# A change to a kernel

A Trainium2 kernel in Tile. Each change is traced through the code before it is run; then its result is given, and at the end why.

## The inputs

From the reference program:

~~~python
kernel_name = 'mk_conv_seq_d2_conv_nchw256_6d8f5b'
~~~

The reference program's inputs, by name, type and shape:

~~~text
x: float32 [4, 256, 64, 64]
L0_conv_wq: float32 [32, 256]
L0_conv_bq: float32 [32]
L0_conv_wk: float32 [32, 256]
L0_conv_bk: float32 [32]
L0_conv_wv: float32 [256, 256]
L0_conv_bv: float32 [256]
L0_conv_gamma: float32 [1]
L1_conv_gn1_w: float32 [256]
L1_conv_gn1_b: float32 [256]
L1_conv_f_w: float32 [96, 256]
L1_conv_f_b: float32 [96]
L1_conv_v_w: float32 [96, 256]
L1_conv_v_b: float32 [96]
L1_conv_proj_w: float32 [256, 96]
L1_conv_proj_b: float32 [256]
L1_conv_sim_alpha: float32 []
L1_conv_sim_beta: float32 []
L1_conv_ls1: float32 [256]
L1_conv_gn2_w: float32 [256]
L1_conv_gn2_b: float32 [256]
L1_conv_mlp_w1: float32 [1024, 256]
L1_conv_mlp_b1: float32 [1024]
L1_conv_mlp_w2: float32 [256, 1024]
L1_conv_mlp_b2: float32 [256]
L1_conv_ls2: float32 [256]
L1_conv_dw_w: float32 [256]
L1_conv_dw_g: float32 [256]
L1_conv_dw_b: float32 [256]
L1_conv_dw_m: float32 [256]
L1_conv_dw_v: float32 [256]
L1_conv_pw_w: float32 [256, 256]
L1_conv_pw_g: float32 [256]
L1_conv_pw_b: float32 [256]
L1_conv_pw_m: float32 [256]
L1_conv_pw_v: float32 [256]
~~~

## The kernel

This version passes the check below. Parts that the changes do not touch are left out, as marked.

~~~python
from contextlib import ExitStack
import concourse.bass as bass
import concourse.tile as tile
from concourse import mybir
from concourse.masks import make_identity
from concourse._compat import with_exitstack
F32 = mybir.dt.float32
F32R = mybir.dt.float32r
AF = mybir.ActivationFunctionType
ALU = mybir.AluOpType
AX = mybir.AxisListType
P = 128
B, C, H, W = 4, 256, 64, 64
N = H * W
KC = C // P
NB = 512
NBLK = N // NB
XT = 1024
D = 32
HEADS, HD = 4, 24
ED = HEADS * HD
HID = 4 * C
GN_EPS = 1e-5
BN_EPS = 1e-3
L2_EPS = 1e-12
RG, GRP = 4, N // NB
LEAD, SLOTS = 11, 10
SEVEN = 7
QW = NB // 2
B21, B11, B12, B22 = range(4)
PAIR = slice(B11, B12 + 1), slice(B21, B22 + 1, 3)
PC = [
    "gn1_w", "gn1_b", "gn2_w", "gn2_b", "ls1", "proj_b", "ls2", "mlp_b2",
    "dw_w", "dw_g", "dw_b", "dw_m", "dw_v", "pw_g", "pw_b", "pw_m", "pw_v",
# ... lines 35 to 57 left out
):
    nc = tc.nc
    PSUM = bass.MemoryType.PSUM
    const = ctx.enter_context(tc.tile_pool(name="const", bufs=1))
    big = ctx.enter_context(tc.tile_pool(name="big", bufs=1))
    spool = ctx.enter_context(tc.tile_pool(name="spool", bufs=3 + SLOTS))
    swap = ctx.enter_context(tc.tile_pool(name="swap", bufs=1))
    work = ctx.enter_context(tc.tile_pool(name="work", bufs=2))
    small = ctx.enter_context(tc.tile_pool(name="small", bufs=2))
    ps_s = ctx.enter_context(tc.tile_pool(name="ps_s", bufs=2, space=PSUM))
    ps_a = ctx.enter_context(tc.tile_pool(name="ps_a", bufs=1, space=PSUM))
    ps_m = ctx.enter_context(tc.tile_pool(name="ps_m", bufs=2, space=PSUM))
    dram = ctx.enter_context(tc.tile_pool(name="dram", bufs=2, space=bass.MemoryType.DRAM))
# ... lines 71 to 83 left out
    def loaded(name, ap, shape):
        t = const.tile(shape, F32, name=name)
        behind.append(lambda: nc.sync.dma_start(out=t, in_=ap))
# ... lines 87 to 91 left out
    wv_s = const.tile([P, KC, C], F32, name="wv_s")
    nc.sync.dma_start(out=wv_s, in_=wv.rearrange("(k p) m -> p k m", p=P))
    bqk_s = const.tile([P, 2], F32, name="bqk_s")
    xs0.append(load_x(0, 1, nc.scalar))
    for r in range(RG):
# ... lines 97 to 99 left out
    gbv = loaded("gbv", bv.rearrange("(k p) -> p k", p=P), [P, KC])
# ... lines 101 to 106 left out
    behind.append(
# ... lines 108 to 113 left out
    def load_mix(b):
        own_w["mix"] = swap.tile([P, KC, 2, 2 * ED + 32], F32, tag="mix", name=f"mix_{b}")
        for f in range(2):
            nc.sync.dma_start(
                out=own_w["mix"][:, :, f, 16 : 16 + 2 * ED],
                in_=wfv.rearrange("(k p) m -> p k m", p=P),
            )
    fvb = const.tile([P, 2 * ED], F32, name="fvb")
    wproj_s = const.tile([ED + 1, C], F32, name="wproj_s")
    ipb = PC.index("proj_b")
    def load_rest():
        load_mix("first")
        nc.sync.dma_start(out=fvb[:, ED:], in_=v_b.partition_broadcast(P))
# ... lines 127 to 132 left out
    wpw_s = loaded("wpw_s", wpw.rearrange("(k p) m -> p k m", p=P), [P, KC, C])
# ... lines 134 to 141 left out
    nc.vector.tensor_tensor(left, ident, avg, ALU.subtract)
# ... lines 143 to 145 left out
    def par(name, k=None):
        i = PC.index(name)
        return pc_s[:, :, i] if k is None else pc_s[:, k, i : i + 1]
# ... lines 149 to 151 left out
    def rsqrt(dst, src, eps, meanwhile=lambda: None):
        nc.vector.tensor_scalar(dst, src, eps, None, ALU.add)
        nc.scalar.activation(dst, dst, AF.Sqrt)
        meanwhile()
        nc.vector.reciprocal(dst, dst)
    dw_d = const.tile([P, KC], F32, name="dw_d")
    dw_e = const.tile([P, KC], F32, name="dw_e")
    pw_s = const.tile([P, KC], F32, name="pw_s")
    pw_e = const.tile([P, KC], F32, name="pw_e")
    lsb1 = const.tile([P, KC], F32, name="lsb1")
    ab = const.tile([P, 2], F32, name="ab")
    wf_t = const.tile([ED, C], F32, name="wf_t")
    fb_w = pv_s[:ED, PV["f_b"] : PV["f_b"] + 1].to_broadcast([ED, P])
    def load_mlp(b):
        w1_s = own_w["w1"] = swap.tile([P, KC, HID], F32, tag="w1", name=f"w1_{b}")
        w2_s = own_w["w2"] = swap.tile([P, HID // P, C], F32, tag="w2", name=f"w2_{b}")
        nc.sync.dma_start(out=w1_s, in_=w1.rearrange("(k p) m -> p k m", p=P))
        nc.sync.dma_start(out=w2_s, in_=w2.rearrange("(k p) m -> p k m", p=P))
        own_w["q"] = [
            w1_s[:, k, h * HID // 2 : (h + 1) * HID // 2] for k in range(KC) for h in range(2)
        ]
    def turn_mlp():
# ... lines 174 to 185 stand in the diff
        nc.vector.tensor_tensor(dw_d, dw_d, par("dw_w"), ALU.mult)
        nc.vector.tensor_tensor(lsb1, par("ls2"), par("mlp_b2"), ALU.mult)
        nc.vector.tensor_tensor(lsb1, lsb1, dw_d, ALU.mult)
# ... lines 189 to 202 stand in the diff
    def group_norm(b, which, stats, fill, between=lambda: None, meanwhile=lambda: None):
        nm = f"{which}_{b}"
        mv = small.tile([P, 2], F32, tag="mv", name=f"mv_{nm}")
        nc.vector.bn_aggr(mv, stats.rearrange("p i s -> p (i s)"))
        ps1 = ps_a.tile([P, NB], F32, tag="a0", name=f"gnm_{nm}")
        nc.tensor.matmul(ps1[:, 0:1], left, mv[:, 0:1], start=True, stop=True)
        nc.tensor.matmul(ps1[:, 1:2], avg, mv[:, 0:1], start=True, stop=True)
# ... lines 210 to 220 left out
        rsqrt(rstd, ps2[:, 0:1], GN_EPS, meanwhile)
# ... lines 222 to 224 left out
        nc.vector.tensor_scalar(ga, par(f"{which}_w"), rstd, None, ALU.mult)
        nc.vector.scalar_tensor_tensor(gb, ga, dv[:, 1:2], par(f"{which}_b"), ALU.mult, ALU.add)
        return ga, gb
    def block(tiles, k, nb):
        o = (nb % 2) * NB
        return tiles[nb // 2][:, k, o : o + NB]
    class Parts:
        pass
    def attention(b, xs, ys):
        own = {}
        stats = small.tile([P, 2 * NBLK, 6], F32, tag="stats", name=f"st1_{b}")
        cells = small.tile([P, KC, NBLK, 4], F32, tag="cells", name=f"cells_{b}")
        qs, ks, slots, mxs, accs, tops, rdens, ts = {}, {}, {}, {}, {}, {}, {}, {}
        def projected(which, i, ps):
            col = 1 if which == "k" else 0
            for k in range(KC):
                for r in range(RG):
# ... lines 242 to 248 left out
        def halves_of(which, i, hi, lo, ps, dma=nc.sync):
            col = 1 if which == "k" else 0
            if which not in own:
                own[which] = dram.tile([NBLK // RG, P, 4, NB], F32, tag=which, name=f"{which}_{b}")
            bias = bqk_s[:, col : col + 1]
            nc.scalar.activation(hi, ps, AF.Identity, bias=bias)
            nc.vector.scalar_tensor_tensor(
                lo, ps, bias, hi.bitcast(F32), ALU.add, ALU.subtract
            )
            rows = own[which][i]
# ... lines 259 to 261 left out
        def stacked(which, nb):
            i, r = divmod(nb, RG)
            return own[which][i, r * D : (r + 1) * D].rearrange("d c n -> (d c) n")
        def staged(name, which, dma=nc.sync):
            st = spool.tile([P, 4, NB], F32R, tag="s", name=f"st_{b}_{name}")
            ps = ps_s.tile([P, 2, NB], F32, tag="s", name=f"pr_{b}_{name}")
# ... lines 268 to 271 left out
        def halved(which, i):
            ps = ps_m.tile([P, NB], F32, tag="m", name=f"{which}p_{b}_{i}")
            parts = [
# ... lines 275 to 278 left out
            halves_of(which, i, *parts, ps)
        vps = {}
        def v_half(i):
            if i == 0:
                own["v"] = big.tile([P, N // P, C], F32, tag="v", name=f"v_{b}")
            if i % 2 == 0:
                vps[0] = ps_m.tile([P, 2, C], F32, tag="m", name=f"vp_{b}_{i // 2}")
# ... lines 286 to 294 left out
            if i % 2:
                nc.scalar.copy(own["v"][:, i - 1 : i + 1, :], vps[0])
# ... lines 297 to 302 left out
        def k_unit(u):
            g = u % GRP
            ks[u] = big.tile([P, NB], F32R, tag="k", bufs=2, name=f"k_{b}_{u}")
            nc.sync.dma_start(out=ks[u].bitcast(F32), in_=stacked("k", g))
        def begun(u):
            nb, g = divmod(u, GRP)
            if u + 1 < units:
# ... lines 310 to 313 left out
            slots[u] = pool.tile([P, 4, 2, QW], F32, tag=tag, name=f"s_{b}_{u}")
            if g == 0:
                tops[nb] = work.tile([P, 2, NB], F32, tag="top", bufs=1, name=f"top_{b}_{nb}")
        def products(u, h):
            sc = ps_s.tile([P, 2, NB], F32, tag="s", name=f"sc_{b}_{u}_{h}")
            k_s = ks[u]
            for r in range(2):
                nc.tensor.matmul(
                    sc[:, r, :],
                    k_s[:, (2 * h + r) * P : (2 * h + r + 1) * P],
                    qs[u // GRP],
                    start=True,
                    stop=True,
                )
            return sc
        def tiles(t):
# ... lines 330 to 335 stand in the diff
                begun(u)
            sc = products(u, h)
# ... lines 338 to 347 stand in the diff
                for h in range(2):
                    half(u, h)()
                return
            begun(u)
            nb, g = divmod(u, GRP)
            s, top = slots[u], tops[nb]
            scs = [products(u, h) for h in range(2)]
            kept(u, 0, scs[0])
            hooks.append(lambda: kept(u, 1, scs[1]))
            def tile_of(h, i):
                return s[:, PAIR[h], i]
            def top_of(i):
                return top[:, i].rearrange("p (h n) -> p h n", h=2)
            for h in range(1 if g == 0 else 0, 2):
                for i in range(2):
                    later.append(
                        lambda h=h, i=i: nc.vector.tensor_tensor(
                            top_of(i), tile_of(0, i) if g == 0 else top_of(i), tile_of(h, i), ALU.max
                        )
                    )
        def fold(nb):
            top = tops[nb]
            nc.vector.tensor_tensor(top[:, 0], top[:, 0], top[:, 1], ALU.max)
        def across(nb, tag="w2"):
            top = tops.pop(nb)
            tp = ps_m.tile([P, 4, P], F32, tag="m", name=f"tt_{b}_{nb}")
            for j in range(4):
                nc.tensor.transpose(tp[:, j, :], top[:, 0, j * P : (j + 1) * P], ident)
# ... lines 376 to 385 left out
        def spare():
            if "few" not in own:
                own["few"] = swap.tile([P, 7, P], F32, tag="mix", name=f"few_{b}")
                nc.gpsimd.memset(own["few"][:, :3], 0.0)
            return own["few"]
        def reduced(src, flipped, low, op, copy=nc.vector.tensor_copy):
# ... lines 392 to 397 left out
            for r in range(4):
                copy(four[:, r], low[r * D : (r + 1) * D, :16])
            yield
            one = low[:D, 3 * D : 4 * D]
            nc.vector.tensor_reduce(
                one[:, :16], low[:D, D : D + 64].rearrange("p (r c) -> p c r", r=4), AX.X, op
            )
            yield one
        def rows(one, low, dst, name):
            nc.vector.transpose(low[:D, :D], one)
            everywhere(dst, low[:16, :D], name)
        def highest(nb):
            top = tops.pop(nb)
            low = spare()[:, nb % 2]
            steps = reduced(top[:, 0], top[:, 1], low, ALU.max, nc.scalar.copy)
            next(steps)
            yield
            next(steps)
            yield
            one = next(steps)
            mb = work.tile([P, NB], F32, tag="w2", bufs=1, name=f"mr_{b}_{nb}")
            rows(one, low, mb, f"mx_{b}_{nb}")
            yield mb
        def known(mb):
            nc.scalar.copy(own["hold"][:, 0], mb)
        def spread(nb, dg):
            own["hold"] = ps_s.tile([P, 2, NB], F32, tag="s", name=f"hold_{b}")
            nc.tensor.matmul(
                own["hold"][:, 0], ones, dg.rearrange("p j n -> p (j n)"), start=True, stop=True
            )
        def exps(u):
            s = slots[u]
            mb = own["hold"][:, 0].rearrange("p (h n) -> p h n", h=2).unsqueeze(2)
            for j in range(2):
                sh = s[:, PAIR[j]]
                nc.vector.tensor_tensor(sh, sh, mb.to_broadcast([P, 2, 2, QW]), ALU.subtract)
            if u % GRP < SEVEN:
                b12 = own["hold"][:, 1].rearrange("p (r n) -> p r n", r=2)
                nc.scalar.activation(b12, s[:, B12], AF.Exp)
                nc.scalar.activation(s[:, B11], s[:, B11], AF.Exp)
            else:
                nc.scalar.activation(s[:, PAIR[0]], s[:, PAIR[0]], AF.Exp)
            nc.scalar.activation(s[:, PAIR[1]], s[:, PAIR[1]], AF.Exp)
        def plus(out, x, y, op=ALU.add):
            nc.gpsimd.tensor_tensor(out, x, y, op)
        def factors(u):
            nb, g = divmod(u, GRP)
            s = slots[u]
            if g == 0:
                accs[nb] = work.tile([P, 2, 2, QW], F32, tag="acc", bufs=1, name=f"acc_{b}_{nb}")
            one, both = accs[nb][:, 0], accs[nb][:, 1]
            if g >= SEVEN:
# ... lines 450 to 456 stand in the diff
            t4s[u] = work.tile([P, 2, QW], F32, tag="t4", bufs=1, name=f"t4_{b}_{u}")
            nc.vector.tensor_tensor(
                t31[u], s[:, B11 : B22 + 1 : 2], b12.to_broadcast([P, 2, 2, QW]), ALU.add
            )
            plus(s[:, B12], t31[u][:, 1], s[:, B11])
            plus(t4s[u], s[:, B12], s[:, B21])
            if g == 0:
                plus(both, s[:, B12], s[:, B21])
            else:
                plus(one, t31[u - 1][:, 1] if g == 1 else one, t31[u][:, 1])
                plus(both, both, t4s[u])
        def left(g):
            v = own["v"][:, RG * g : RG * (g + 1)].rearrange("p (j r) (h n) -> p j h r n", j=2, h=2)
            return v[:, 0, 0], v[:, 1, 0], v[:, 0, 1], v[:, 1, 1]
        def sums(g):
            if "sums" not in own:
                own["sums"] = [
                    spool.tile([P, GRP, 2, P], F32, tag="s", name=f"sum{j}_{b}") for j in range(3)
                ]
            a11, a12, a21, a22 = left(g)
            s2, s3, s4 = (t[:, g] for t in own["sums"])
            return [
                lambda: plus(s3, a21, a11, ALU.subtract),
                lambda: plus(a21, a22, a21, ALU.subtract),
                lambda: plus(s2, a21, a11),
                lambda: plus(s4, a12, s2, ALU.subtract),
            ]
        def weigh(u, av, part):
            g, s = u % GRP, slots[u]
            if g >= SEVEN:
                c = part // 2
                for t in (0, 1) if part % 2 == 0 else (2, 3):
                    apart = c == 1 and g == SEVEN and t == 0
                    for h in (slice(0, 1), slice(1, 2)) if apart else (slice(0, 2),):
                        nc.tensor.matmul(
                            av[2 + c].rearrange("p (h n) -> p h n", h=2)[:, h],
                            own["v"][:, RG * g + t, c * P : (c + 1) * P],
                            s[:, PAIR[t // 2], t % 2][:, h],
                            start=False,
                            stop=(g == GRP - 1 and t == RG - 1),
# ... lines 497 to 499 left out
            s2, s3, s4 = (t[:, g] for t in own["sums"])
# ... lines 501 to 509 left out
            for i in ((1, 5), (7, 2), (6, 4), (3,))[part]:
                bank, half_, a, t = terms[i]
                for r in range(2):
                    nc.tensor.matmul(
                        av[bank][:, half_ * QW : (half_ + 1) * QW],
                        a[:, r],
                        t[:, r],
                        start=(g == 0 and r == 0 and i in (1, 7, 2, 4)),
                        stop=(g == SEVEN - 1 and r == 1 and i in (5, 6)),
                    )
        def gather(nb):
            acc = accs.pop(nb)
# ... lines 522 to 537 stand in the diff
                ((t[:, ::3], av[2].rearrange("p (h n) -> p h n", h=2), ALU.add),),
                (
                    (t[:, 1], av[3][:, :QW], ALU.subtract),
                    (t[:, 2], av[3][:, QW:], ALU.add),
                ),
            )[c]:
                nc.vector.scalar_tensor_tensor(dst, src, pvc("gamma"), dst, ALU.mult, op)
        def total(nb):
# ... lines 546 to 548 left out
            steps = reduced(rdens[nb], flipped, low, ALU.add, nc.scalar.copy)
            next(steps)
            yield
            next(steps)
            yield
            one = next(steps)
            nc.vector.reciprocal(one[:, :16], one[:, :16])
            rows(one, low, rdens[nb], f"rd_{b}_{nb}")
# ... lines 557 to 560 left out
        def leave(nb):
            t = ts[nb].rearrange("p (h k) n -> p h k n", h=2)
            nc.gpsimd.tensor_tensor(t, t, over(nb), ALU.mult)
            if "t" not in own:
                own["t"] = dram.tile([NBLK // 2, P, KC, 2, NB], F32, tag="t", name=f"att_{b}")
        def sent(nb):
            t = ts.pop(nb)
            for k in range(KC):
                nc.sync.dma_start(out=own["t"][nb // 2][:, k, nb % 2], in_=rows_of(t, k))
        def rows_of(t, k):
            return t[:, ::3] if k == 0 else t[:, 1:3]
        def load(i):
            ys.append(load_x(b, i))
        def shift(i):
            for k in range(KC):
                nc.scalar.activation(
                    ys[i][:, k], ys[i][:, k], AF.Identity, bias=gbv[:, k : k + 1]
                )
        def back(i):
# ... lines 580 to 592 stand in the diff
        def pooled(nb):
            o = (nb % 2) * NB
            nc.vector.tensor_reduce(
                cells[:, :, nb, :],
                ys[nb // 2][:, :, o : o + NB].rearrange("p k (h a w) -> p k a h w", h=8, a=4),
                AX.XY,
                ALU.add,
            )
        units = NBLK * GRP
        dgs, t31, t4s = {}, {}, {}
        def alone():
            table(AF.Identity)
            for i in range(3):
                v_pair(i)
            staged("first", (("k", 0), ("q", 0)))
# ... lines 608 to 612 left out
            for g in range(4):
                for f in sums(g):
                    f()
            for u in range(GRP):
                if u == 0:
                    staged("second", (("k", 1), ("q", 1)))
                hooks, maxima = [], []
                score(u, hooks, maxima)
# ... lines 621 to 637 stand in the diff
            spread(0, dgs["dg"])
# ... lines 639 to 650 stand in the diff
                todo.append(half(p, h))
                if h and p % GRP == GRP - 1:
                    todo.append(lambda nb=p // GRP: fold(nb))
# ... lines 654 to 673 stand in the diff
                        f()
            for u in range(units):
                nb, g = divmod(u, GRP)
                more = nb + 1 < NBLK
                ripe = more and g == (5 if nb else 6)
                if g == 0:
                    done, av = av, [
                        pool.tile([P, NB], F32, tag=tag, name=f"av{c}_{b}_{nb}")
                        for c, (pool, tag) in enumerate(
                            ((ps_a, "a0"), (ps_a, "a1"), (ps_m, "m"), (ps_m, "m"))
                        )
                    ]
# ... lines 686 to 695 stand in the diff
                    f()
                if nb and g == 0:
                    complete(nb - 1, done, 1)
                elif nb and g == 1:
                    den = total(nb - 1)
                    next(den)
                elif nb and g == 2:
                    next(den)
# ... lines 704 to 736 stand in the diff
            table(AF.Sqrt)
            two = ps_s.tile([P, 2, NB], F32, tag="s", name=f"den_{b}_{nb}")
            den, inv = two[:, 0], two[:, 1]
            for j in range(4):
                nc.tensor.matmul(
                    den[j * D : (j + 1) * D, :P],
                    ones[:, :D],
# ... lines 744 to 747 left out
            complete(nb, av, 1)
            fill(2)
            rec = work.tile([P, P], F32, tag="top", bufs=1, name=f"rec_{b}_{nb}")
# ... lines 751 to 759 left out
            nc.scalar.copy(rdens[nb], inv)
            fill(6)
            t = ts[nb].rearrange("p (h k) n -> p h k n", h=2)
            nc.vector.tensor_tensor(t, t, over(nb), ALU.mult)
            add_one(nb)
            seen(nb)
            return stats, cells, lambda: pooled(nb)
        parts = Parts()
# ... lines 768 to 774 stand in the diff
            (20, lambda: halved("k", 1)),
            (14, lambda: halved("q", 0)),
            (13, lambda: halved("k", 0)),
        ):
            parts.projections[i:i] = [f]
        return parts
    h64_q = h64[:ED].rearrange("p (q h m) -> p q h m", q=4, h=HEADS)
    def cluster(b, ys, stats, cells, rest, fill, gelu, nxt, maxima, turn):
# ... lines 783 to 789 left out
        def norm(nb):
            xns[nb] = xn = work.tile(
                [P, KC, NB], F32, tag=("t", "acc")[nb % 2], bufs=1, name=f"xn1_{b}_{nb}"
            )
            for k in range(KC):
                dst = xn[:, k, :].rearrange("p (f h w) -> p f h w", f=2, h=8)
                src = block(ys, k, nb).rearrange("p (h f w) -> p f h w", h=8, f=2)
# ... lines 797 to 824 left out
        scr = work.tile([P, 2 * NB], F32, tag="top", bufs=1, name=f"scr_{b}")
        bests = [scr[:, f * 64 : (f + 1) * 64] for f in range(2)]
        rc, crn = scr[:, P : P + 64], scr[:, P + 64 : 2 * P]
        sums = scr[:, 2 * P : 2 * P + ED]
# ... lines 829 to 843 left out
        for k in range(KC):
            nc.tensor.matmul(
                wc[:, k, :], wf_t[:, k * P : (k + 1) * P], cbd[:ED, 0], start=True, stop=True
            )
        nc.tensor.matmul(wc[:, 2, :], fb_w, cbd[:ED, 0], start=True, stop=True)
        rsqrt(crn, lens[:, :64], L2_EPS)
# ... lines 850 to 877 left out
        def similar(f):
            sg = sgs[f]
            rsqrt(prns[f], prns[f], L2_EPS, lambda: table(AF.Gelu_apprx_tanh))
            nc.vector.tensor_tensor(quad(sg), quad(sg), over_m(prns[f]), ALU.mult)
            nc.scalar.activation(sg, sg, AF.Tanh, scale=ab[:, 0:1], bias=ab[:, 1:2])
            if f == 0:
                gelu(0)
                table(AF.Sqrt)
# ... lines 886 to 909 left out
        def heads(nb):
            fh, o = nb // 4, nb % 4
            f = vf[nb // 2][:, nb % 2, :, :ED]
            (nc.gpsimd if nb < NBLK - 1 else nc.vector).tensor_tensor(f, f, f, ALU.mult)
# ... lines 914 to 919 left out
        for nb in range(NBLK):
            fh, o = nb // 4, nb % 4
            if 1 < nb + 1 < NBLK:
# ... lines 923 to 925 left out
            xn = xns.pop(nb)
            ps = ps_s.tile([P, 2, 2, C], F32, tag="s", name=f"fv_{b}_{nb}")
# ... lines 928 to 1019 left out
        g_s = work.tile([P, C], F32, tag="acc", bufs=1, name=f"g_{b}")
# ... lines 1021 to 1024 left out
        def seen(hb, c):
            for q in range(4):
                nc.vector.bn_stats(stats2[:, 4 * q + 2 * hb + c, :], pieces[hb, c, q])
# ... lines 1028 to 1084 left out
    def late_block(b, y, gab):
        nb = NBLK - 1
        ob = out[b].rearrange("(k p) h w -> p k (h w)", p=P)
        held = {}
        def begin():
            held["x"] = spool.tile([P, 2, KC, NB], F32, tag="s", name=f"xl_{b}")
            held["y"] = spool.tile([P, 2, KC, NB], F32, tag="s", name=f"yl_{b}")
            for k in range(KC):
                nc.gpsimd.tensor_copy(held["y"][:, 0, k], y[k])
                nc.scalar.activation(
                    held["x"][:, 0, k],
                    y[k],
                    AF.Identity,
                    scale=gab[:, k : k + 1],
                    bias=gab[:, KC + k : KC + k + 1],
                )
            x = held["x"]
            nc.gpsimd.tensor_tensor(x[:, 1, 0], x[:, 0, 0], x[:, 0, 1], ALU.subtract)
        def hidden(j):
            return held["h", j // 4][:, j % 4]
        def first(j, k):
            if k == 0:
                if j % 4 == 0:
                    held["h", j // 4] = spool.tile([P, 4, NB], F32, tag="s", name=f"hl_{b}_{j}")
                held["p"] = ps_m.tile([P, NB], F32, tag="m", name=f"hlp_{b}_{j}")
# ... lines 1110 to 1122 left out
        def second(j, c):
            if j == 0:
                held["a", c] = ps_m.tile([P, NB], F32, tag="m", name=f"mol_{b}_{c}")
# ... lines 1126 to 1146 left out
        def last(c, k):
            if k == 0:
                held["p"] = ps_m.tile([P, NB], F32, tag="m", name=f"pwl_{b}_{c}")
            x = held["x"]
            nc.tensor.matmul(
                held["p"],
                pw_q[2 * k + c],
                held["y"][:, 1, 0] if k and c else x[:, 1, k],
                start=(k == 0),
                stop=(k == KC - 1),
            )
            if k:
                nc.scalar.activation(
                    x[:, 0, c],
                    held["p"],
                    AF.Relu,
                    scale=pw_s[:, c : c + 1],
                    bias=pw_e[:, c : c + 1],
                )
                nc.sync.dma_start(out=ob[:, c, nb * NB : (nb + 1) * NB], in_=x[:, 0, c])
# ... lines 1167 to 1184 left out
    def mlp(b, ys, stats2, fill, nxt, blocks, turned, maxima):
# ... lines 1186 to 1205 left out
        def norm(nb, eng):
# ... lines 1207 to 1216 left out
            def parts():
# ... lines 1218 to 1229 left out
        def last(nb, beside, eng):
            zs = pairs.pop(nb)
            eng.tensor_tensor(zs[:, 0, 1], zs[:, 1, 0], zs[:, 1, 1], ALU.subtract)
            if beside:
                ps = [
                    ps_m.tile([P, NB], F32, tag="m", name=f"pw{c}_{b}_{nb}") for c in range(KC)
                ]
            else:
                two = ps_s.tile([P, 2, NB], F32, tag="s", name=f"pw_{b}_{nb}")
                ps = [two[:, c, :] for c in range(KC)]
            for c in range(KC):
                for k in range(KC):
                    nc.tensor.matmul(
                        ps[c],
                        pw_q[2 * k + c],
                        zs[:, 0, 1] if k and c else zs[:, 1, k],
                        start=(k == 0),
                        stop=(k == KC - 1),
                    )
            for c in range(KC):
                rectified(c, zs[:, 0, c], ps[c])
                leave(nb, c, zs[:, 0, c])
# ... lines 1252 to 1257 left out
        def factors(eng, src, dst):
            e, f, g, h = quarters(src)
            t2, t4, t3, _ = quarters(dst)
            yield eng.tensor_tensor(f, f, e, ALU.subtract)
            yield eng.tensor_tensor(t2, h, f, ALU.subtract)
            yield eng.tensor_tensor(t3, e, t2, ALU.subtract)
            yield eng.tensor_tensor(t4, t2, g, ALU.subtract)
# ... lines 1265 to 1282 left out
        def second_by_seven(nb, acc, hs, j, own, ahead):
            h1, h2, h3, h4 = quarters(hs)
            one, end = j == 0, j == h_n - 1
# ... lines 1286 to 1311 left out
        def early(nb, acc):
            yb = block(ys, 0, nb)
            nc.scalar.copy(quarters(pairs[nb][:, 1])[0], acc[1][:, :HB])
            nc.vector.scalar_tensor_tensor(yb, acc[0], par("ls2", 0), yb, ALU.mult, ALU.add)
        def first(nb, j, todo, slots, meanwhile=lambda: None):
# ... lines 1317 to 1337 left out
        def seven(n, ws, src, sums, dst, act, todo, slots, meanwhile=lambda: None):
# ... lines 1339 to 1342 left out
            def banks(i):
                return ps_s.tile([P, 2, NB], F32, tag="s", name=f"h{i}_{b}_{n}")
            def plus(dst, ps, term):
                nc.vector.tensor_tensor(dst, ps, term, ALU.add)
                if drips:
                    drips.pop(0)()
            def mo(i):
                for _ in range(slots[i]):
                    next(todo, None)
# ... lines 1352 to 1358 left out
            nc.scalar.copy(h1, p)
            plus(h2, u, h1)
# ... lines 1361 to 1366 left out
            plus(h3, u, h2)
            plus(h4, q, h3)
            act(3, h4)
            plus(h2, q, h2)
            plus(h2, v, h2)
# ... lines 1372 to 1379 left out
            plus(h1, p, h1)
            act(0, h1)
            plus(h3, u, h3)
            act(2, h3)
            mo(3)
        def finish(nb, acc):
            def relu(c):
                nc.scalar.activation(
                    pairs[nb][:, 1, c, :],
                    block(ys, c, nb),
                    AF.Relu,
                    scale=dw_d[:, c : c + 1],
                    bias=dw_e[:, c : c + 1],
                )
            def scaled(y, term, c):
                nc.vector.scalar_tensor_tensor(y, term, par("ls2", c), y, ALU.mult, ALU.add)
            if len(acc) == KC:
                for c in range(KC):
                    scaled(block(ys, c, nb), acc[c], c)
                    relu(c)
                return
            _, _, z, w = acc
            p7, p5, p6, p4 = (t[:, i * HB : (i + 1) * HB] for t in (z, w) for i in range(2))
            own = pairs[nb][:, 1]
            d1, d2, d3, d4 = quarters(own)
            y0, y1 = block(ys, 0, nb), block(ys, 1, nb)
# ... lines 1406 to 1410 left out
            drips.append(lambda: scaled(y0, own[:, 0], 0))
            drips.extend([lambda: None] * 3)
            drips.append(
# ... lines 1414 to 1419 left out
            hooks.append(lambda: relu(0))
            return lambda: relu(1)
        hooks, drips = [], []
        def hook():
            while hooks:
                hooks.pop(0)()
        def rest():
            if maxima:
                maxima.pop(0)()
        acc, todo, slots = None, iter(()), (0,) * 4
        own = ahead = iter(())
        at = {(u, 3): u for u in range(1, 7)} | {(7, 2): 7}
        if blocks < NBLK:
            at |= {(6, 1): 6, (6, 2): 7}
            del at[6, 3]
        for nb in range(blocks):
            end = nb == blocks - 1
            for j in range(4):
# ... lines 1438 to 1442 left out
                pw = (lambda: last(nb - 1, True, nc.gpsimd)) if end and j == 2 else lambda: None
                hs = first(nb, j, todo, slots, pw)
# ... lines 1445 to 1448 left out
                if nxt and nb:
                    for _ in range(2 if j == 0 else 1):
                        if nxt.sums:
                            nxt.sums.pop(0)()
                if j == 0:
                    if nb:
                        rectify = finish(nb - 1, acc)
                    acc = [
# ... lines 1457 to 1459 left out
                    if not end:
                        acc += [
                            ps_m.tile([P, NB], F32, tag="m", name=f"mo{c}_{b}_{nb}")
                            for c in range(2, 4)
                        ]
                    elif nxt:
# ... lines 1466 to 1468 left out
                        nxt.q_block(1)
                elif j == 1:
# ... lines 1471 to 1473 left out
                    if not end:
                        ahead = norm(nb + 1, nc.gpsimd)
                        if nb:
                            own = factors(nc.gpsimd, pairs[nb - 1][:, 1], pairs[nb - 1][:, 0])
                        else:
                            own = left_factors()
                elif j == 2 and nb and not end:
                    pointwise(nb - 1)
                scored = nxt and (nb, j) in at
                if scored:
                    copies = []
                    nxt.score(at[nb, j], copies, maxima)
                    copies.pop()()
                if len(acc) == KC:
                    todo = second(nb, acc, hs, j)
                    slots = (2, 1, 0, 1) if scored else (0, 1, 1, 2)
                else:
                    todo = second_by_seven(nb, acc, hs, j, own, ahead)
                    slots = (0, 2, 2, 3)
                    if scored:
                        slots = (3, 1, 2, 1)
                    elif j == 2 and nb:
                        slots = (3, 1, 0, 3)
        for _ in range(2):
            next(todo)
        if nxt:
            while maxima:
                rest()
            nxt.fold(0)
            nxt.maximum()
        table(AF.Exp)
        for _ in todo:
            pass
# ... lines 1507 to 1516 stand in the diff
                y.append(work.tile([P, NB], F32, tag=f"w{k}", bufs=1, name=f"y_{b}_{k}"))
# ... lines 1518 to 1523 stand in the diff
            for _ in range(min(n, len(todo))):
                todo.pop(0)()
        return fill
    with tc.manual_schedule():
        here = attention(0, xs0, [])
        here.alone()
        late = None
        for b in range(B):
            xs1 = []
            nxt = attention(b + 1, xs1, []) if b + 1 < B else None
            def next_x():
                if nxt:
                    xs1.append(load_x(b + 1, len(xs1)))
            begin, todo, gelu = late or (
                lambda: None,
                list(nxt.projections) if nxt else [],
# ... lines 1540 to 1542 left out
            stats, cells, rest = here.weighting(
                next_x, fill, (lambda: None) if b else derived, begin
            )
            turned = []
            def turn():
                if nxt:
                    turn_mlp()
                turned.extend(turn_w2(b, not nxt))
            maxima = []
            stats2 = cluster(b, here.ys, stats, cells, rest, fill, gelu, nxt, maxima, turn)
            late = mlp(b, here.ys, stats2, fill, nxt, NBLK - (b == B - 2), turned, maxima)
            here = nxt
def _laid_out(i):
# ... lines 1556 to 1561 left out
    wqk = np.zeros((C, 2, P), f)
# ... lines 1563 to 1600 left out
def kernel(**inputs):
# ... lines 1602 to 1605 left out
    for name, a in _laid_out(inputs).items():
        arrays[f"in_{name}"] = a
        args.append(
            nc.dram_tensor(f"in_{name}", a.shape, mybir.dt.from_np(a.dtype), kind="ExternalInput").ap()
        )
    args.append(nc.dram_tensor("out_0", (B, C, H, W), F32, kind="ExternalOutput").ap())
# ... lines 1612 to 1615 left out
~~~

## The check

Each version is built for the chip and then run in the instruction-level simulator with its race detector on. The run must end, and the outputs must be finite and agree with the reference within bounds. A version can fail by a data race, a semaphore race, a deadlock, NaN or inf, wrong values, a read of memory that it has not written, or a refusal by the build. The simulator fills memory that was never written with NaN and refuses most reads of bytes that still belong to an earlier tile. Tile gives a tile its slot at its first write; tiles of one tag take their slots in the order in which the code first writes them, while other ready work may be reordered; a deadlock over slots is found when the kernel is built.

## Change 1, to the kernel above

~~~diff
--- before.py
+++ after.py
@@ -174,12 +174,15 @@
         _, w_cd, _, w_d = own_w["q"]
         nc.gpsimd.tensor_tensor(w_cd, w_cd, w_d, ALU.add)
         nc.gpsimd.tensor_scalar(w_d, w_d, -1.0, None, ALU.mult)
+    def roots():
+        for s, v in ((dw_d, "dw_v"), (pw_s, "pw_v")):
+            rsqrt(s, par(v), BN_EPS)
+        table(AF.Exp)
     def derived():
-        for s, e, g, v, m, b_ in (
-            (dw_d, dw_e, "dw_g", "dw_v", "dw_m", "dw_b"),
-            (pw_s, pw_e, "pw_g", "pw_v", "pw_m", "pw_b"),
+        for s, e, g, m, b_ in (
+            (dw_d, dw_e, "dw_g", "dw_m", "dw_b"),
+            (pw_s, pw_e, "pw_g", "pw_m", "pw_b"),
         ):
-            rsqrt(s, par(v), BN_EPS)
             nc.vector.tensor_tensor(s, s, par(g), ALU.mult)
             nc.vector.tensor_tensor(e, s, par(m), ALU.mult)
             nc.vector.tensor_tensor(e, par(b_), e, ALU.subtract)
@@ -189,14 +192,15 @@
         nc.vector.tensor_tensor(dw_e, dw_e, lsb1, ALU.add)
         nc.vector.tensor_scalar(gbv, gbv, pvc("gamma"), None, ALU.mult)
         nc.vector.tensor_scalar(ab, pv_s[:, PV["alpha"] : PV["alpha"] + 2], 0.5, None, ALU.mult)
-        tps = ps_s.tile([P, 2, NB], F32, tag="s", name="wf_p")[:, 0]
+    def wf():
+        tps = ps_m.tile([P, NB], F32, tag="m", name="wf_p")
         for k in range(KC):
             nc.tensor.transpose(
                 tps[:ED, k * P : (k + 1) * P], own_w["mix"][:, k, 0, 16 : 16 + ED], ident
             )
         nc.tensor.matmul(tps[:, C : C + ED], fb_w, ident[:ED, :ED], start=True, stop=True)
-        nc.vector.tensor_copy(wf_t, tps[:ED, :C])
-        nc.vector.tensor_copy(fvb[:, :ED], tps[:, C : C + ED])
+        nc.scalar.copy(wf_t, tps[:ED, :C])
+        nc.scalar.copy(fvb[:, :ED], tps[:, C : C + ED])
     gab = const.tile([P, 2 * KC], F32, name="gab")
     def table(f):
         nc.scalar.activation(probe, probe, f)
@@ -330,6 +334,10 @@
             return t.rearrange("p r (h n) -> p r h n", h=2)
         def kept(u, h, sc):
             nc.scalar.copy(slots[u][:, PAIR[h]].rearrange("p h r n -> p r h n"), tiles(sc))
+        held = []
+        def opened():
+            while held:
+                held.pop()()
         def half(u, h):
             nb, g = divmod(u, GRP)
             if h == 0:
@@ -338,10 +346,13 @@
             kept(u, h, sc)
             top = tops[nb]
             if g:
-                return lambda: nc.vector.tensor_tensor(top, sc, top, ALU.max)
+                def against():
+                    opened()
+                    nc.vector.tensor_tensor(top, sc, top, ALU.max)
+                return against
             if h:
-                first = slots[u][:, PAIR[0]].rearrange("p h r n -> p r h n")
-                return lambda: nc.vector.tensor_tensor(tiles(top), tiles(sc), first, ALU.max)
+                a, z = (slots[u][:, q].rearrange("p h r n -> p r h n") for q in PAIR)
+                held.append(lambda: nc.vector.tensor_tensor(tiles(top), a, z, ALU.max))
             return lambda: None
         def score(u, hooks=None, later=None):
             if hooks is None:
@@ -450,7 +461,8 @@
                 if g == SEVEN:
                     plus(both, both, one, ALU.subtract)
                 for acc, q in ((both, B11), (one, B12), (both, B21), (one, B22)):
-                    plus(acc, acc, s[:, q])
+                    eng = nc.vector if acc is one and nb == NBLK - 1 else nc.gpsimd
+                    eng.tensor_tensor(acc, acc, s[:, q], ALU.add)
                 return
             b12 = own["hold"][:, 1].rearrange("p (r n) -> p r n", r=2).unsqueeze(1)
             t31[u] = work.tile([P, 2, 2, QW], F32, tag="t13", name=f"t13_{b}_{u}")
@@ -522,16 +534,16 @@
             rdens[nb] = work.tile([P, NB], F32, tag="rden", bufs=1, name=f"rden_{b}_{nb}")
             for h in range(2):
                 plus(rdens[nb][:, h * QW : (h + 1) * QW], acc[:, 1 - h, 0], acc[:, 1 - h, 1])
-        def clear(nb, av):
+        def clear(nb, av, eng):
             t = ts[nb] = work.tile([P, 4, QW], F32, tag="t", bufs=1, name=f"t_{b}_{nb}")
             def two(bank):
                 return bank.rearrange("p (h n) -> p h n", h=2)
             nc.scalar.activation(t[:, ::3], two(av[0]), AF.Identity, scale=pvc("gamma"))
             nc.scalar.activation(t[:, 1:3], two(av[1]), AF.Identity, scale=pvc("gamma"))
-            plus(t[:, 1], t[:, 1], t[:, 0], ALU.subtract)
-            plus(t[:, 3], t[:, 1], t[:, 3], ALU.subtract)
-            plus(t[:, 1], t[:, 1], t[:, 2])
-            plus(t[:, 2], t[:, 2], t[:, 3])
+            eng.tensor_tensor(t[:, 1], t[:, 1], t[:, 0], ALU.subtract)
+            eng.tensor_tensor(t[:, 3], t[:, 1], t[:, 3], ALU.subtract)
+            eng.tensor_tensor(t[:, 1], t[:, 1], t[:, 2], ALU.add)
+            eng.tensor_tensor(t[:, 2], t[:, 2], t[:, 3], ALU.add)
         def complete(nb, av, c):
             t = ts[nb]
             for dst, src, op in (
@@ -580,13 +592,18 @@
             nc.gpsimd.dma_start(
                 out=ys[i], in_=own["t"][i].rearrange("p k b n -> p k (b n)"), accum_op=ALU.add
             )
-        def join(y, t, k):
-            nc.vector.scalar_tensor_tensor(y, y, gbv[:, k : k + 1], t, ALU.add, ALU.add)
+        def back_one(nb):
+            nc.gpsimd.dma_start(
+                out=block_all(nb), in_=own["t"][nb // 2][:, :, nb % 2], accum_op=ALU.add
+            )
+        def block_all(nb):
+            o = (nb % 2) * NB
+            return ys[nb // 2][:, :, o : o + NB]
         def add_one(nb):
             t = ts.pop(nb)
             for k in range(KC):
                 y = block(ys, k, nb).rearrange("p (h n) -> p h n", h=2)
-                join(y, rows_of(t, k), k)
+                nc.vector.tensor_tensor(y, y, rows_of(t, k), ALU.add)
         def seen(nb):
             for c in range(KC):
                 nc.vector.bn_stats(stats[:, 2 * nb + c, :], block(ys, c, nb))
@@ -621,17 +638,21 @@
                 for f in hooks + maxima:
                     f()
                 v_pair(u + GRP)
-                if u % 2 and 4 + u // 2 < SEVEN:
-                    for f in sums(4 + u // 2):
-                        f()
                 if u == 3:
                     load_rest()
+                if u == 6:
+                    roots()
             fold(0)
+            for g in range(4, SEVEN):
+                for f in sums(g):
+                    f()
             dgs["dg"] = across(0)
+            half(GRP, 0)
             spread(0, dgs["dg"])
+            wf()
+            half(GRP, 1)
             exps(0)
             factors(0)
-            score(GRP)
         def maximum():
             dgs["dg"] = across(0, "t")
         def first():
@@ -639,12 +660,11 @@
         at = {}
         def due_at(u, part, p, h):
             at.setdefault((u, part), []).append((p, h))
-        for p in range(GRP + (b == 0), units):
-            i = p - GRP - (b == 0)
-            q = ((14 * i + 10) // 5, (14 * i + 17) // 5) if b else (3 * i + 2, (6 * i + 7) // 2)
+        for p in range(GRP + 1, units):
+            i = p - GRP - 1
+            q = (7 * i // 2, (14 * i + 7) // 4)
             for h in range(2):
-                at_least = max(RG * (p - LEAD), RG * 6 if p >= 2 * GRP else 0) + 2 * h
-                due_at(*divmod(max(q[h], at_least), RG), p, h)
+                due_at(*divmod(max(q[h], RG * (p - LEAD) + 2 * h), RG), p, h)
         def due(u, part):
             todo = []
             for p, h in at.get((u, part), ()):
@@ -654,20 +674,19 @@
             return todo
         def weighting(next_x, fill, early, begin):
             mb, av, den, peak = None, None, iter(()), iter(())
+            views = {units - 8 + i: i for i in range(6)} | {units - 1: 6}
             def tail(u):
                 for at_u, f in (
                     (units - 11, lambda: load(0)),
                     (units - 10, lambda: (load(1), shift(0), back(0))),
                     (units - 9, lambda: (load(2), shift(1), back(1))),
                     (units - 8, lambda: (load(3), shift(2), back(2))),
-                    (units - 8, lambda: (seen(0), pooled(0), seen(1))),
-                    (units - 7, lambda: (pooled(1))),
-                    (units - 6, lambda: (seen(2), pooled(2))),
-                    (units - 5, lambda: (seen(3), pooled(3), next_x(), next_x())),
-                    (units - 4, lambda: (seen(4), pooled(4), load_mix(b), next_x())),
+                    (units - 7, lambda: shift(3)),
+                    (units - 5, lambda: (next_x(), next_x())),
+                    (units - 4, lambda: (load_mix(b), next_x())),
                     (units - 4, lambda: b == B - 1 and load_mlp(b)),
-                    (units - 3, lambda: (seen(5), pooled(5), add_one(6), next_x(), begin())),
-                    (units - 2, lambda: (seen(6), pooled(6), b < B - 1 and load_mlp(b))),
+                    (units - 3, lambda: (next_x(), begin())),
+                    (units - 2, lambda: (back_one(6), b < B - 1 and load_mlp(b))),
                     (units - 1, lambda: b == B - 1 and turn_mlp()),
                 ):
                     if u == at_u:
@@ -686,10 +705,10 @@
                 maxima = due(u, 0)
                 if g == GRP - 1:
                     gather(nb)
-                    if more:
+                    if more and nb == 0:
                         known(mb)
                 if g == SEVEN:
-                    clear(nb, av)
+                    clear(nb, av, nc.gpsimd if more else nc.vector)
                 if g + 1 < GRP or more:
                     exps(u + 1)
                 for f in maxima:
@@ -704,33 +723,43 @@
                 elif ripe:
                     peak = highest(nb + 1)
                     next(peak)
-                    next(peak)
+                if u == 0:
+                    early()
+                if u in views:
+                    seen(views[u])
                 weigh(u, av, 0)
                 for f in due(u, 1):
                     f()
                 weigh(u, av, 1)
+                if g == GRP - 1 and not more:
+                    complete(nb, av, 0)
+                if more and nb and g == GRP - 2:
+                    known(mb)
                 maxima = due(u, 2)
                 if g + 1 < GRP or more:
                     factors(u + 1)
                 if ripe:
+                    next(peak)
                     mb = next(peak)
                 for f in maxima:
                     f()
+                if u in views:
+                    pooled(views[u])
                 weigh(u, av, 2)
                 for f in due(u, 3):
                     f()
+                if g == 5:
+                    opened()
                 if nb and g == 1:
                     next(den)
                 elif nb and g == 4:
                     leave(nb - 1)
-                elif nb and g == 5 and nb < NBLK - 1:
+                elif nb and g == 5:
                     sent(nb - 1)
                 weigh(u, av, 3)
-                if u == 1:
-                    early()
                 if g == 3 and nb + 2 < NBLK:
                     q_block(nb + 2)
-                if g == GRP - 1:
+                if g == GRP - 1 and more:
                     complete(nb, av, 0)
                 tail(u)
             nb = NBLK - 1
@@ -768,7 +797,7 @@
         parts.ys, parts.alone, parts.weighting = ys, alone, weighting
         parts.factors, parts.sums = factors, [lambda g=g, i=i: sums(g)[i]() for g in range(SEVEN) for i in range(4)]
         parts.score, parts.fold, parts.q_block, parts.k_unit = score, fold, q_block, k_unit
-        parts.maximum, parts.first, parts.exps = maximum, first, exps
+        parts.maximum, parts.first, parts.exps, parts.half = maximum, first, exps, half
         parts.projections = [lambda i=i: v_half(i) for i in range(N // P)]
         for i, f in (
             (27, lambda: halved("q", 1)),
@@ -1507,10 +1536,6 @@
         if nxt:
             nxt.first()
         finish(blocks - 1, acc)
-        if nxt:
-            nxt.exps(0)
-            nxt.factors(0)
-        last(blocks - 1, False, nc.vector)
         if blocks < NBLK:
             y = []
             for k in range(KC):
@@ -1518,6 +1543,14 @@
                 nc.gpsimd.tensor_copy(y[k], block(ys, k, NBLK - 1))
             nc.gpsimd.tensor_copy(gab[:, :KC], ga)
             nc.gpsimd.tensor_copy(gab[:, KC:], gb)
+        if nxt:
+            nxt.half(GRP, 0)
+            nxt.exps(0)
+        last(blocks - 1, bool(nxt), nc.vector)
+        if nxt:
+            nxt.half(GRP, 1)
+            nxt.factors(0)
+        if blocks < NBLK:
             return late_block(b, y, gab)
     def filler(todo):
         def fill(n):
~~~

### Trace

1. Hunks in order.
 - `roots()` takes the two `rsqrt` calls out of `derived`.
 - `wf()` takes the weight transposes. It uses `ps_m` tag "m" and copies with `nc.scalar`.
 - `held`/`opened` defer the first write of `tops[nb]` (work, "top", one slot) and read `slots[u]` instead of PSUM.
 - `factors` sends the `one` adds of the last block's `g >= SEVEN` unit to VectorE. `clear` takes an engine.
 - `join` is gone. `back_one` and `block_all` appear, and `add_one` no longer adds `gbv`.
 - `alone` is reordered around `half(GRP, ·)`, `spread` and `wf`.
 - The due times change.
 - `views`, `tail`, `known`, `early`, `peak`, `complete` and `sent` move.
 - In `mlp`, `half(GRP, 0)` and `exps(0)` come before `last`, which now uses `ps_m` when `nxt` exists. The `y`/`gab` copies move up.

2. `roots`/`derived`. `roots()` runs at u == 6 of `alone`, after `load_rest()` at u == 3. It writes `dw_d` and `pw_s`. `derived` multiplies both, now as `early()` at weighting u = 0, batch 0. The writer precedes the reader by name. `gbv` is scaled there, and its first printed reader is `shift(0)` at u = 54.

3. `wf`. It reads `own_w["mix"]`. Could "few" (same swap tag, one slot) have replaced it? `spare()` is first called through `highest(1)` at u = 6 of weighting, later than `wf()`. The output is one 2 KiB bank: columns 0..255 by two transposes, 256..351 by a matmul with start. Start clears bits, not data, and nothing accumulates there. ScalarE may read PSUM, so the copies are legal.

4. PSUM "s" has two slots. In `alone`: `half(8,0)` takes one, and its only reader is the `kept` copy, because g == 0 now returns an empty lambda. `spread` then takes `hold`, which lives to the last `exps`. `half(8,1)` takes the slot that `kept` released. In `mlp`, `first()` presumably takes `hold`. Would `last` then need a second "s" slot? `last(blocks - 1, bool(nxt), nc.vector)` takes two "m" tiles when `nxt` exists. The end block's `acc` has only KC tiles, as `if not end` guards the extra "m" pair. Two "m" slots are enough.

5. Due times: i = p − 9, q = (7i//2, (14i+7)//4).
 - p = 9: 0, 1. p = 10: 3, 5. p = 11: 7, 8. p = 12: 10, 12.
 - p = 15: 21, 22. p = 16: 24, 26. p = 17: 28, 29.
 - p = 23: 49, 50. p = 24: 52, 54. p = 26: floor 60, 62. p = 63: 208, 210.
 - No part gets two halves, so one free "s" slot serves them. p = 8 is no longer in the table, but both `alone` and `mlp` call both of its halves.

6. Is `tops[nb+1]` folded before `highest`?
 - nb = 0: `fold(1)` runs at tick 22 (u = 5, part 2), `highest(1)` at u = 6.
 - nb = 1: `fold(2)` at tick 50 (u = 12), `highest(2)` at u = 13.
 - nb = 6: `fold(7)` at tick 210 (u = 52), `highest(7)` at u = 53.
 Each is in time.

7. `held` and the one "top" slot. p = 16 is put in `held` at u = 6 part 2. The next `against` is p = 17 at u = 7, after `mb = next(peak)`. p = 24: half 1 at u = 13 part 2, then `mb` is taken, then `if g == 5: opened()` after part 3. So the new top's first write follows all steps on the old one. p = 8 opens at u = 0 through p = 9. Does `exps` overwrite the slot first? `exps(16)` is called at u = 15, long after. Values: `a` and `z` are the exact copies `kept` made, with views "p r h n" matching `tiles(top)`, so the maximum is unchanged.

8. Score slots. Eleven are live at u = 0 part 3 (0..10), and the steady state reaches twelve through the unchanged LEAD floor. The pool choice for `slots[u]` is left out. Slot 8 is now first written before `last` reads `pairs`. Could it wait on that tile? Nine score tiles and three sums make 12 of 13 in `spool` at most. One further live pair would still fit, since `last(nb - 1, True, ...)` has already drained the earlier pair. Where `pairs` lives is not printed, so this stays a modest risk.

9. `q` and `k`. `half(8)` needs `qs[1]`, and `nxt.q_block(1)` stands in the end block. p = 16 at u = 6 follows `q_block(2)` at u = 3. p = 32 at u = 21 follows `q_block(4)` at u = 19.

10. `known`. For nb ≥ 1 it overwrites `hold[:, 0]` at g = 6 after part 1. Does unit g = 7 still need the old maximum? `exps(u + 1)` at the head of g = 6 has already read it, and `factors` reads `hold[:, 1]` only. `mb` comes at g = 5. For nb = 0, `mb` comes at u = 6 part 2 and `known` at u = 7, before `exps(8)`. Both orders are right.

11. Last block. At u = 63 `weigh` parts 0 and 1 write `av[2]` (c = 0), with stop at t = 3 in part 1. `complete(nb, av, 0)` reads `av[2]` just after, and parts 2 and 3 write `av[3]`, another bank. `clear` set `ts[7]` in the same trip. `factors(63)` mixes GpSimd and VectorE on `acc`. `plus(both, both, one, subtract)` reads `one` first, and Tile orders the cross-engine pair. All operands are SBUF fp32.

12. Residual. `load(3)` is at u = 56, and `shift(3)` at 57 adds `gbv` to blocks 6 and 7. `leave(6)` is at 60. `sent(6)` is at 61, since the `nb < NBLK - 1` limit is gone. `back_one(6)` is at 62 on [P, KC, NB] on both sides. `seen(6)` is at 63 before part 0, `pooled(6)` after part 2. Block 7 gets bias from `shift(3)` and t from `add_one(7)`. Is the bias added twice? `join` is removed, so it is added once. The accumulating DMA's row reads bytes that two sync DMAs wrote. The Trainium skill's page on DMA bandwidth and descriptors says a dependent DMA must wait on the first one's semaphore; Tile records that DRAM tile's accesses and emits the wait. An accumulate must also have no neighbour on its bytes: `shift(3)` is before it, `seen(6)` after, and both overlap block 6, so both are ordered.

13. `views`: 56..61 give blocks 0..5, 63 gives 6. `back(0)`, `back(1)`, `back(2)` are at 54, 55, 56, and blocks 4 and 5 are first read at 60 and 61. `sent(5)` at u = 53 precedes `back(2)`. Every statistic is written once.

14. `sums(4..6)` now run after all `v_pair` calls and before weighting, on tiles first written by `sums(0)`. In `mlp`, the copies of `y` and `gab` read `ys` block 7 and `ga`/`gb`, which the printed lines of `last` do not write.

15. Weighing. No certain fault appears. The riskiest new access is `slots[8]` written ahead of `last`, bounded by the count of 12 in 13; next is `back_one(6)`, closed by `sent(6)` one trip earlier and Tile's tracking. The forecast is a pass, with the unseen placement of `pairs` as the remaining doubt.

Verdict before the run: it passes the check (chance of passing: 80 in 100).

### Result

The version passed the check. It also gave the right result on a Trainium2 chip.

## Why change 1 passed

A near version deadlocked:

~~~text
DeadlockException: Deadlock detected!
Tile s_3_8_15188 (needed by I-15193, InstTensorCopy from kernel.py::336) is waiting for a slot of tag 's' of pool 'spool' (bufs=13); all of that tag's slots are held by s_3_0_13756, s_3_1_14153, s_3_2_14359, s_3_3_14565, s_3_4_14771, s_3_5_14977, s_3_6_15070, s_3_7_15121, sum0_3_13993, sum1_3_13994, sum2_3_13995, x_2_3_12936, xn2_2_6_14866.
Tile sc_3_8_1_15210 (needed by I-15211, InstMatmult from kernel.py::325) is waiting for a slot of tag 's' of pool 'ps_s' (bufs=2); all of that tag's slots are held by hold_3_15180, sc_3_8_0_15190.
If the tiles on a line above must be live at the same time, raise bufs= for their tag or give some of them another tag.
[cut]
~~~

From that version to this one:

~~~diff
--- before.py
+++ after.py
@@ -1537,4 +1537,11 @@
             nxt.first()
         finish(blocks - 1, acc)
+        if blocks < NBLK:
+            y = []
+            for k in range(KC):
+                y.append(work.tile([P, NB], F32, tag=f"w{k}", bufs=1, name=f"y_{b}_{k}"))
+                nc.gpsimd.tensor_copy(y[k], block(ys, k, NBLK - 1))
+            nc.gpsimd.tensor_copy(gab[:, :KC], ga)
+            nc.gpsimd.tensor_copy(gab[:, KC:], gb)
         if nxt:
             nxt.half(GRP, 0)
@@ -1545,10 +1552,4 @@
             nxt.factors(0)
         if blocks < NBLK:
-            y = []
-            for k in range(KC):
-                y.append(work.tile([P, NB], F32, tag=f"w{k}", bufs=1, name=f"y_{b}_{k}"))
-                nc.gpsimd.tensor_copy(y[k], block(ys, k, NBLK - 1))
-            nc.gpsimd.tensor_copy(gab[:, :KC], ga)
-            nc.gpsimd.tensor_copy(gab[:, KC:], gb)
             return late_block(b, y, gab)
     def filler(todo):
~~~

The tightest place is the turn from batch 2 to batch 3, where `nxt.half(GRP, 0)` writes a ninth score tile before `last` has read its pair. Tag `s` of `spool` has `3 + SLOTS` = 13 slots. The near version's message lists 13 holders: scores `s_3_0` to `s_3_7` (8), `sum0` to `sum2` (3), `xn2_2_6` and `x_2_3`. There the copies `nc.gpsimd.tensor_copy(y[k], block(ys, k, NBLK - 1))`, the last printed readers of `x_2_3`, stood after both halves and `last`. So `s_3_8` waited for a slot that only later instructions could free. The second message line follows from it: `sc_3_8_0` waits for its copy into `s_3_8`, `hold_3` keeps the other `ps_s` slot, and `sc_3_8_1` has none.

In this version the copies follow `finish(blocks - 1, acc)` and precede `nxt.half(GRP, 0)`. `x_2_3` can be released, and `s_3_8` takes its slot: 9 + 3 + 1 = 13, exactly full. `xn2_2_6` may stay until `last`.

The rule comes from the code's order, the stated slot behaviour and the message: under `tc.manual_schedule()`, a tile's first write may not need a slot whose holder is released only by instructions that stand behind that write, on its engine or through work that waits for it. The near version gave no program, so nothing of it reached a chip.

The trace in hindsight. Step 8 asked the deciding question but closed it on a wrong count. It says "Nine score tiles and three sums make 12 of 13 in `spool` at most"; `xn2_2_6` is also live there, so the passing order fills 13 of 13. It never counts `x_2_3`, whose release decides the case. Step 15 repeats the false bound, "bounded by the count of 12 in 13". Step 14 reached the moved copies but checked only their values, not that they free a slot.

Step 8 left the home of `pairs` open; the message puts `xn2_2_6` in `spool`. Step 4's guess that `first()` takes `hold` agrees with `hold_3_15180` in the message. Step 3 rests partly on the left-out body of `across`. The due times of step 5 recount correctly. Two placements are loose, without effect on the result: `opened()` at g == 5 (step 7) stands after `due(u, 3)` but before `weigh(u, av, 3)`, and `pooled(6)` (step 12) stands before `weigh(u, av, 2)`, not after it.

To carry over. When a tile's first write moves ahead of other work, list every holder of its tag at that point, input tiles of the previous batch included, and check that enough of them have their last reader written earlier.
